# A change to a kernel

A Trainium2 kernel in raw Bass. Each change is traced through the code before it is run; then its result is given, and at the end why.

## The inputs

From the reference program:

~~~python
kernel_name = 'mk_gnn_resnorm_d2_gnn_r32_3a46ba'
~~~

The reference program's inputs, by name, type and shape:

~~~text
x: float32 [50000, 160]
src: int32 [25000]
dst: int32 [25000]
edge_attr_16: float32 [25000, 16]
edge_attr_4: float32 [25000, 4]
edge_attr_64: float32 [25000, 64]
node_vec1: float32 [50000, 1]
L0_gnn_lin1_ws: float32 [64, 64]
L0_gnn_lin1_wv: float32 [32, 32]
L0_gnn_fc_w1: float32 [64, 64]
L0_gnn_fc_w2: float32 [64, 224]
L0_gnn_sc_ws: float32 [64, 96]
L0_gnn_sc_wv: float32 [32, 32]
L0_gnn_lin2_ws: float32 [96, 96]
L0_gnn_lin2_wv: float32 [128, 32]
L1_gnn_Wfc1: float32 [16, 64]
L1_gnn_Wfc2: float32 [64, 192]
L1_gnn_Wsc0: float32 [64, 64]
L1_gnn_Wsc1: float32 [32, 32]
L1_gnn_Wl1_0: float32 [64, 64]
L1_gnn_Wl1_1: float32 [32, 32]
L1_gnn_Wl2_s: float32 [96, 64]
L1_gnn_Wl2_v: float32 [96, 32]
L1_gnn_Wa: float32 [96, 1]
~~~

## The kernel

This version passes the check below. Parts that the changes do not touch are left out, as marked.

~~~python
import math
import numpy as np
import concourse.bass as bass
from concourse import mybir
from contextlib import ExitStack
F32 = mybir.dt.float32
I32 = mybir.dt.int32
ALU = mybir.AluOpType
ACT = mybir.ActivationFunctionType
P = 128
N, E = 50000, 25000
S, V = 64, 32
D = S + 3 * V
M = S + 2 * V
PAIR = 2 * P
NP = -(-E // PAIR)
T = 4
GROUP = T * P
NG = -(-N // GROUP)
N_PAD = NG * GROUP
ROWS = N_PAD + PAIR
# ... lines 22 to 24 left out
LAYERS = [
    dict(R=64, W=224, SO=96, SG=96, ROW=192, cross=True),
    dict(R=16, W=192, SO=65, SG=64, ROW=162, cross=False),
]
PACK = [("fc1_0", 2 * H), ("fc1_1", 2 * H), ("fc2_0", 224), ("fc2_1", 384),
        ("lin1_m0", M), ("lin1_m1", M), ("lin1_z0", 2 * V), ("lin1_z1", 2 * V),
# ... lines 31 to 37 left out
def wait_count(eng, sem, n):
    if not isinstance(n, int) or n > 0:
        eng.wait_ge(sem, n)
def run_stages(eng, base, count, depth, stages, unroll=4):
    assert (count - depth) % unroll == 0
    for k in range(base, base + depth):
        for lag, f in stages:
            if k - lag >= base:
                f(k - lag, k - lag - base, (k - lag) % unroll)
    with eng.Fori(base + depth, base + count - unroll + 1, unroll) as i:
        for r in range(unroll):
            for lag, f in stages:
                f(i + (r - lag), i + (r - lag - base), (base + depth + r - lag) % unroll)
    for k in range(base + count, base + count + depth):
# ... lines 52 to 57 stand in the diff
    return (j - turn) * (per // ring) + per
# ... lines 59 to 64 stand in the diff
def program(nc, A, out):
    ctx = ExitStack()
    with ctx:
        def sb(name, shape, dt=F32):
            return ctx.enter_context(nc.sbuf_tensor(name, shape, dt))
        def two(name, shape, dt=F32):
            return [sb(f"{name}{u}", shape, dt) for u in range(2)] * (RING // 2)
        def four(name, shape, dt=F32):
            return [sb(f"{name}{u}", shape, dt) for u in range(4)] * (RING // 4)
        def eight(name, shape, dt=F32):
            return [sb(f"{name}{u}", shape, dt) for u in range(RING)]
        def sem(name):
            return ctx.enter_context(nc.semaphore(name))
# ... lines 78 to 81 left out
        x1_rows = dram("x1_rows", (N_PAD, D))
        base_rows = dram("base_rows", (N_PAD, D))
        table = [dram(f"table{l}", (ROWS, LAYERS[l]["ROW"])) for l in range(2)]
        ident = sb("ident", [P, P])
        weights = sb("weights", [P, PACKED])
        def packed(name, rows=P):
            return weights[0:rows, PLACE[name]]
# ... lines 89 to 97 left out
        zeros = sb("zeros", [P, 16 * 192])
        earlier = sb("earlier", [P, PAIR])
        spare_row = sb("spare_row", [P, NP, 2])
        spare_i = sb("spare_i", [P, NP, 2], I32)
        minus_half = sb("minus_half", [P, 2 * T])
        dst_all = sb("dst_all", [P, NP * 2], I32)
        attr_all = sb("attr_all", [P, NP * 2, 6])
        ea_all = sb("ea_all", [P, NP * 2, 6])
        row_all = sb("row_all", [P, NP * 2], I32)
        dst_f = sb("dst_f", [P, NP * 2])
        to_spare = sb("to_spare", [P, NP * 2])
# ... lines 109 to 115 stand in the diff
        xz = two("xz", [P, 2, V])
        hidT = two("hidT", [P, P])
        hs = two("hs", [P, 2, D + 2 * V])
        mid = two("mid", [P, 2, 352])
        midT = two("midT", [P, 6, P])
        msg = [two(f"msg{l}_", [P, 2, LAYERS[l]["ROW"]]) for l in range(2)]
# ... lines 122 to 128 stand in the diff
        dot = two("dot", [P, 2, V])
        is_later = two("is_later", [P, 2])
        step = two("step", [P, 2])
        junk = sb("junk", [P, 3 * P])
# ... lines 133 to 145 stand in the diff
            sb(n, [P, 2 * T]) for n in ("apart", "apart2", "var_in", "var4", "half_rstd")]
        both = sb("both", [P, 2 * T, 2])
        minus_and_two = sb("minus_and_two", [P, 2, 2 * T])
        norm2 = [sb(f"norm{h}", [P, 2, 2 * T]) for h in range(RING // 2)]
        shift = [norm2[u // 2][:, 0, u % 2 * T:(u % 2 + 1) * T] for u in range(RING)]
        rstd = [norm2[u // 2][:, 1, u % 2 * T:(u % 2 + 1) * T] for u in range(RING)]
        y = four("y", [P, T, D])
        small2 = [sb(f"small{h}", [P, 4, 2, T]) for h in range(RING // 2)]
        W1 = LAYERS[1]["ROW"]
        tab1_2 = [w[:, :, 0:T * W1].rearrange("p g (t c) -> p g t c", c=W1) for w in tab2]
# ... lines 156 to 159 left out
        xgT_ps = bank(0, 384).rearrange("p (k e) -> p k e", k=3)
        hidT_ps = bank(1)[:, 384:512]
        h_ps = bank(1, 2 * D).rearrange("p (t c) -> p t c", t=2)
        w_ps = [ps[:, 1024:2048].rearrange("p (t c) -> p t c", t=2)[:, :, 0:LAYERS[0]["W"]],
                bank(2, 2 * LAYERS[1]["W"]).rearrange("p (t c) -> p t c", t=2)]
        midT_ps = bank(4, 768).rearrange("p (k e) -> p k e", k=6)
        o_ps = [bank(6, 2 * (L["SO"] + 128)).rearrange("p (t c) -> p t c", t=2) for L in LAYERS]
        sum_ps = [bank(7, 2 * L["ROW"]).rearrange("p (t c) -> p t c", t=2) for L in LAYERS]
# ... lines 168 to 170 left out
        x0_ps = [rows_of(4 + 2 * u, D) for u in range(2)]
        x1T_ps = bank(5, 2 * P)
        z1T_ps = bank(5)[:, 2 * P:3 * P]
        n1_ps = bank(3, 2 * D).rearrange("p (t c) -> p t c", t=2)
        n0_ps, x0_ps = [b * (RING // 2) for b in (n0_ps, x0_ps)]
        s_w = sem("weights_loaded")
        s_all = sem("edge_arrays_loaded")
        s_fill = sem("weights_cleared")
# ... lines 179 to 185 stand in the diff
        s_drow = sem4("dst_row_loaded")
        s_gather = [sem(f"rows_gathered{u}") for u in range(RING)]
        s_scat = sem4("sums_scattered")
        s_sptick = sem("sp_waited")
        s_atick = sem("act_waited")
        s_dtick = sem("dve_waited")
        s_xz = sem("z_gathered_together")
        s_xgT = sem("xg_turned")
# ... lines 194 to 199 left out
        s_ea = sem("edge_attr_scaled")
# ... lines 201 to 219 left out
        s_sumsb = sem("pair_sums_copied")
# ... lines 221 to 264 left out
        for l in range(2):
            SG = LAYERS[l]["SG"]
            v32 = 1 / math.sqrt(32.0)
            scales += [(lin1_m[l][:, 0:S], 1 / 8), (lin1_m[l][:, S:M], v32), (lin1_z[l][:, :], v32),
                       (self_m[l][:, 0:SG], 1 / 8), (self_m[l][:, SG:SG + 2 * V], v32), (self_z[l][:, :], v32)]
        def planes(ap):
            return ap.rearrange("p t (i c) -> p t i c", c=V)
        block = ctx.enter_context(nc.Block())
        @block.sync
        def _(sp):
            sp.dma_start(src_all[:, :], A["src_col"]).then_inc(s_src, 16)
            sp.dma_start(weights[:, :], A["weights"]).then_inc(s_w, 16)
            sp.dma_start(dst_all[:, :], A["dst_col"]).then_inc(s_all, 16)
            sp.dma_start(attr_all[:, :, :].rearrange("p a b -> p (a b)"), A["attr6"]).then_inc(s_all, 16)
# ... lines 279 to 308 stand in the diff
                    sp.sem_inc(s_sptick, 1)
                    sp.dma_start(x1g[v][:, :, :].rearrange("p t c -> p (t c)"),
                                 x1_rows[bass.ds(m * GROUP, GROUP), :].rearrange("(p t) c -> p (t c)", t=T)).then_inc(s_x1[v], 32)
                def store_base(g, m, u):
                    v = u % 4
                    sp.wait_ge(s_z1, 2 * (g + 1 - NG))
                    sp.dma_start(base_rows[bass.ds(m * GROUP, GROUP), :].rearrange("(p t) c -> p (t c)", t=T),
                                 x1g[v][:, :, :].rearrange("p t c -> p (t c)")).then_inc(s_bstore[v], 16)
                assert NP == NG
                if l == 1:
# ... lines 319 to 326 stand in the diff
                    sp.dma_start(xzT[u][:, :], A["xzT"][bass.ds(m, 1)].rearrange("a k n -> k (a n)")).then_inc(s_nxT[u], 16)
                def load_base(g, m, u):
                    wait_count(sp, s_res, g - 7)
                    sp.sem_inc(s_sptick, 1)
                    sp.dma_start(x1g[u][:, :, :].rearrange("p t c -> p (t c)"),
                                 base_rows[bass.ds(m * GROUP, GROUP), :].rearrange("(p t) c -> p (t c)", t=T)).then_inc(s_base[u], 16)
                def load_table(g, m, u):
                    if isinstance(m, int) and m == 0:
                        for v in range(4):
                            sp.wait_ge(s_scat[v], stored((l + 1) * NP, v, 32))
# ... lines 337 to 341 left out
                    sp.dma_start(tab2[u // 2][:, u % 2, 0:T * W],
                                 table[l][bass.ds(m * GROUP, GROUP), :].rearrange("(p t) c -> p (t c)", t=T)).then_inc(s_nx[u], 16)
                def store_last():
                    to = x1_rows if l == 0 else out
                    for m in range(NG - SHARED, NG):
                        u = (l * NG + m) % RING
                        sp.wait_ge(s_y, l * NG + m + 1)
                        sp.wait_ge(s_yrest, SHARED * l + m - (NG - SHARED) + 1)
                        sp.dma_start(to[m * GROUP:(m + 1) * GROUP, :].rearrange("(p t) c -> p (t c)", t=T),
                                     y[u][:, :, :].rearrange("p t c -> p (t c)")).then_inc(s_store[u], 16)
                if l == 0:
# ... lines 353 to 362 stand in the diff
                sp.wait_ge(s_store[u], stored(2 * NG, u))
        @block.gpsimd
        def _(pool):
            nc.gpsimd.memset(ident[:, :], 0.0)
            nc.gpsimd.memset(earlier[:, :], 1.0)
            nc.gpsimd.memset(minus_half[:, :], -0.5)
            nc.gpsimd.memset(minus_and_two[:, :, :], 2.0)
            nc.gpsimd.iota(spare_i[:, :, :], pattern=[[0, NP], [P, 2]], base=N_PAD, channel_multiplier=1).then_inc(s_step, 1)
            pool.wait_ge(s_step, 1)
            nc.gpsimd.affine_select(out=ident[:, :], in_=ident[:, :], compare_op=ALU.not_equal, fill=1.0,
                                    base=0, pattern=[[-1, P]], channel_multiplier=1)
            nc.gpsimd.affine_select(out=earlier[:, P:PAIR], in_=earlier[:, P:PAIR], compare_op=ALU.is_gt, fill=0.0,
                                    base=0, pattern=[[-1, P]], channel_multiplier=1)
            nc.gpsimd.tensor_copy(spare_row[:, :, :], spare_i[:, :, :]).then_inc(s_pconst, 1)
# ... lines 377 to 389 stand in the diff
                    if l == 0:
                        pool.wait_ge(s_row, j + 1)
# ... lines 392 to 414 stand in the diff
                    h = u // 2
                    st = stats2[h][:, :, :, :].rearrange("p g t s -> p (g t) s")
                    tt, ts = nc.gpsimd.tensor_tensor, nc.gpsimd.tensor_scalar
                    pool.wait_ge(s_bn, g + 1)
                    tt(apart[:, :], st[:, :, 1], st[:, :, 4], ALU.subtract)
                    tt(both[:, :, :], st[:, :, 1:3], st[:, :, 4:6], ALU.add).then_inc(s_p1, 2)
                    pool.wait_ge(s_p1, g + 1)
                    tt(apart2[:, :], apart[:, :], apart[:, :], ALU.mult)
                    ts(var_in[:, :], both[:, :, 1], 4.0 / D, 4.0 * EPS, ALU.mult, ALU.add).then_inc(s_p2, 2)
                    ts(minus_and_two[:, 0, :], both[:, :, 0], -1.0, None, ALU.mult)
                    pool.wait_ge(s_p2, g + 1)
                    tt(var4[:, :], var_in[:, :], apart2[:, :], ALU.add).then_inc(s_p3, 2)
# ... lines 427 to 429 left out
                    tt(norm2[h][:, :, :], minus_and_two[:, :, :], half_rstd[:, :].unsqueeze(1).to_broadcast([P, 2, 2 * T]),
                       ALU.mult).then_inc(s_shift, 2)
                def factor(g, m, u):
# ... lines 433 to 438 left out
                    tt(q[:, 1, :, :], a_all[:, bass.ds(m - 1, 2), :], q[:, 1, :, :], ALU.mult).then_inc(s_q3, 2)
# ... lines 440 to 443 left out
                def tanh_argument(g, m, u):
# ... lines 445 to 448 left out
                    half = half_a[:, bass.ds(m, 1), :].rearrange("p g t -> p (g t)").unsqueeze(2).to_broadcast([P, T, V])
                    nc.gpsimd.tensor_tensor(gate[u][:, :, :], tab[u][:, :, S:96], half, ALU.mult).then_inc(s_arg, 1)
                def gated_half(g, m, u):
# ... lines 452 to 455 left out
                    nc.gpsimd.tensor_tensor(planes(res[u][:, b, S:D]), planes(tab[u][:, b, 96:192]),
                                            gate[u][:, b, :].unsqueeze(2).to_broadcast([P, T // 2, 3, V]), ALU.mult).then_inc(s_fhalf, 1)
                if l == 0:
                    run_stages(pool, 0, NG, 18, [(3, gated_half), (0, tanh_argument), (6, powers)], RING)
                else:
                    run_stages(pool, NG, NG, 10, [(0, factor), (5, powers)], RING)
        @block.tensor
        def _(pe):
            mm, turn = nc.tensor.matmul, nc.tensor.transpose
            pe.wait_ge(s_scaled, 1)
            pe.wait_ge(s_pconst, 1)
            for l in range(2):
                L = LAYERS[l]
                SO, R2 = L["SO"], 2 * L["R"]
                def turn_x(j, m, u):
                    pe.wait_ge(s_gather[u], landed(j, u, RING, 32))
# ... lines 472 to 478 stand in the diff
                    wait_count(pe, s_hidsb, j)
                    mm(hidT_ps, fc1[l][:, :], attrT[u][:, :], start=True, stop=True).then_inc(s_hid, 1)
                def first_map(j, m, u):
                    pe.wait_ge(s_xgTsb, j + 1)
                    wait_count(pe, s_hs, j)
                    pe.wait_ge(s_hidsb, j + 1)
                    for t in range(2):
                        mm(h_ps[:, t, 0:M], xgT[u][:, t, :], lin1_m[l][:, :], start=True, stop=True)
                    mm(h_ps[:, :, M:D], xgT[u][:, 2, :], lin1_z[l][:, :], start=True, stop=True).then_inc(s_h, 1)
                def edge_weights(j, m, u):
# ... lines 489 to 496 left out
                def turn_mid(j, m, u):
                    pe.wait_ge(s_mid, j + 1)
                    wait_count(pe, s_midTsb, j)
                    for c in range(2):
                        for t in range(2):
                            last = turn(midT_ps[:, 2 * c + t, :], mid[u][:, t, c * P:(c + 1) * P], ident[:, :])
                    if L["cross"]:
                        for t in range(2):
                            last = turn(midT_ps[0:96, 4 + t, :], mid[u][:, t, 256:352], ident[:, :])
                    last.then_inc(s_midT, 1)
                def second_map(j, m, u):
# ... lines 508 to 519 left out
                def sum_pair(j, m, u):
# ... lines 521 to 523 left out
                    wait_count(pe, s_sumsb, j)
                    mm(sum_ps[l][:, 0, :], same0[u][:, :], msg[l][u][:, 0, :], start=True, stop=False)
                    mm(sum_ps[l][:, 0, :], same1[u][:, 0:P], msg[l][u][:, 1, :], start=False, stop=True)
                    mm(sum_ps[l][:, 1, :], same1[u][:, P:PAIR], msg[l][u][:, 1, :], start=True, stop=True).then_inc(s_sum, 1)
                def turn1(g, b, u):
                    v = u % 4
                    pe.wait_ge(s_x1[v], landed(g, first_of(v, 4), 4, 32))
                    pe.wait_ge(s_x1z, g + 1 - NG)
                    wait_count(pe, s_nTsb, 2 * (g - NG) + b)
                    for t in range(2):
                        last = turn(x1T_ps[:, t * P:(t + 1) * P], x1g[v][:, 2 * b + t, 0:M], ident[:, :])
                    if b == 0:
                        last = turn(z1T_ps, x1z[v][:, :, :], ident[:, :])
                    last.then_inc(s_nT, 1)
                def nodes1(g, b, u):
# ... lines 539 to 541 left out
                    for t in range(2):
                        q = slice((2 * b + t) * P, (2 * b + t + 1) * P)
                        mm(n1_ps[:, t, 0:M], xT[v][:, q], self_m[1][:, :], start=True, stop=True)
                    mm(n1_ps[:, :, M:D], z1T[v][:, :], self_z[1][:, b * 2 * V:(b + 1) * 2 * V], start=True, stop=True).then_inc(s_n1, 1)
# ... lines 546 to 548 left out
                    turn1(g, 1, u)
                def nodes1a(g, m, u):
                    nodes1(g, 0, u)
                def nodes1b(g, m, u):
                    nodes1(g, 1, u)
                if l == 1:
                    pe.wait_ge(s_added, NG)
                    for _ in range(2 * WARM):
# ... lines 557 to 568 stand in the diff
                    o = n0_ps[u]
                    for t in range(T):
                        mm(o[:, t, 0:160], xT[u][:, t * P:(t + 1) * P], self_m[0][:, :], start=True, stop=True)
                    for b in range(2):
                        last = mm(o[:, 2 * b:2 * b + 2, 160:192], zT[u][:, :], self_z[0][:, b * 2 * V:(b + 1) * 2 * V],
                                  start=True, stop=True)
                    last.then_inc(s_np, 1)
                def turn_back(g, m, u):
                    wait_count(pe, s_res, g - 1)
                    for t in range(T):
                        turn(x0_ps[u][:, t, 0:M], xT[u][:, t * P:(t + 1) * P], ident[:, :])
                    for b in range(2):
                        q = slice(b * 2 * V, (b + 1) * 2 * V)
                        last = turn(x0_ps[u][:, 2 * b:2 * b + 2, M:D], zT[u][q, :], ident[q, q])
                    last.then_inc(s_xb, 1)
                if l == 0:
                    pe.wait_ge(s_sumsb, NP)
                    for _ in range(WARM):
                        mm(ps[:, 0:512], ident[:, :], zeros[:, 0:512], start=True, stop=True)
                    run_stages(pe, 0, NG, 10, [(0, nodes0), (3, turn_back)], RING)
        @block.scalar
        def _(act):
            copy = nc.scalar.copy
            for l in range(2):
                L = LAYERS[l]
                SO, W = L["SO"], L["ROW"]
                def copy_h(j, m, u):
                    act.wait_ge(s_h, j + 1)
                    if not (isinstance(j, int) and j == (l + 1) * NP - 1):
                        act.wait_ge(s_hid, j + 2)
                    wait_count(act, s_mid, j - 1)
                    copy(hs[u][:, :, 0:D], h_ps[:, :, :])
                    copy(hs[u][:, :, D:D + 2 * V], h_ps[:, :, S:S + 2 * V]).then_inc(s_hs, 1)
                def hidden_act(j, m, u):
                    act.wait_ge(s_hid, j + 1)
                    wait_count(act, s_wd, j - 1)
                    nc.scalar.activation(hidT[u][:, :], hidT_ps, ACT.Silu).then_inc(s_hidsb, 1)
# ... lines 606 to 612 stand in the diff
                    copy(xgT[u][:, 0:2, :], xgT_ps[:, 0:2, :])
                    copy(xgT[u][0:2 * V, 2, :], xgT_ps[0:2 * V, 2, :]).then_inc(s_xgTsb, 1)
                def copy_message(j, m, u):
                    act.wait_ge(s_o, j + 1)
                    wait_count(act, s_sum, j - 1)
                    copy(msg[l][u][:, :, 0:SO], o_ps[l][:, :, 0:SO]).then_inc(s_ms, 1)
                def copy_midT(j, m, u):
                    act.wait_ge(s_midT, j + 1)
                    wait_count(act, s_o, j - 1)
                    last = copy(midT[u][:, 0:4, :], midT_ps[:, 0:4, :])
                    if L["cross"]:
                        last = copy(midT[u][0:96, 4:6, :], midT_ps[0:96, 4:6, :])
# ... lines 625 to 632 stand in the diff
                    wait_count(act, s_nT, 2 * (g - 1 - NG))
                    copy(x1z[v][:, :, :], x1g[v][:, :, M:D]).then_inc(s_x1z, 1)
                def copy_nT(g, b, u):
                    v = u % 4
                    act.wait_ge(s_nT, 2 * (g - NG) + b + 1)
                    wait_count(act, s_n1, 2 * (g - NG - 3) + b)
                    last = copy(xT[v][:, 2 * b * P:2 * (b + 1) * P], x1T_ps)
                    if b == 0:
                        last = copy(z1T[v][:, :], z1T_ps)
                    last.then_inc(s_nTsb, 1)
                def copy_nTa(g, m, u):
                    copy_nT(g, 0, u)
# ... lines 645 to 656 stand in the diff
                    for t in range(T):
                        a = a_all[:, bass.ds(m, 1), t:t + 1].rearrange("p g t -> p (g t)")
                        last = nc.scalar.activation(res[u][:, t, 0:S], tab[u][:, t, 0:S], ACT.Silu, scale=a)
                    last.then_inc(s_silu, 1)
                    act.wait_ge(s_arg, g + 1)
                    nc.scalar.activation(gate[u][:, :, :], gate[u][:, :, :], ACT.Tanh).then_inc(s_gate, 1)
                def normalise(g, m, u):
                    act.wait_ge(s_shift, g + 1)
                    wait_count(act, s_store[u], landed(g - 4, u % 4, 4))
                    for t in range(T // 2 if shared(m) else T):
                        last = nc.scalar.activation(y[u][:, t, :], res[u][:, t, :], ACT.Identity,
                                                    scale=rstd[u][:, t:t + 1], bias=shift[u][:, t:t + 1])
                    last.then_inc(s_y, 1)
                def store(g, m, u):
# ... lines 671 to 675 left out
                    act.dma_start(to[bass.ds(m * GROUP, GROUP), :].rearrange("(p t) c -> p (t c)", t=T),
                                  y[u][:, :, :].rearrange("p t c -> p (t c)")).then_inc(s_store[u], 16)
                run_stages(act, l * NG, NG, 10 if l else 18, ([(8, normalise), (9, store), (0, gates)] if l == 0 else [(9, store), (8, normalise)]), RING)
        @block.vector
        def _(dve):
            tt, stt = nc.vector.tensor_tensor, nc.vector.scalar_tensor_tensor
            nc.vector.memset(zeros[:, :], 0.0).then_inc(s_fill, 1)
# ... lines 683 to 691 left out
            nc.vector.tensor_scalar(half_a[:, :, :], a_all[:, :, :], 0.5, None, ALU.mult).then_inc(s_half, 1)
            nc.vector.tensor_copy(dst_f[:, :], dst_all[:, :]).then_inc(s_dstf, 1)
            dve.wait_ge(s_dstf, 1)
            tt(to_spare[:, :], spare_row[:, :, :].rearrange("p j t -> p (j t)"), dst_f[:, :], ALU.subtract).then_inc(s_tsp, 1)
            dve.wait_ge(s_tsp, 1)
            for l in range(2):
                L = LAYERS[l]
                SO = L["SO"]
# ... lines 700 to 706 stand in the diff
                    if l == 0:
                        dve.wait_ge(s_ea, j + 1)
                    wait_count(dve, s_midT, j - 1)
                    h, w, o = hs[u], w_ps[l], mid[u]
                    hv = h[:, :, S:D + 2 * V].rearrange("p t (i c) -> p t i c", c=V)
                    def comp(k):
                        return ea_all[:, bass.ds(m * 2, 2), k:k + 3].unsqueeze(3).to_broadcast([P, 2, 3, V])
                    def e0(t):
                        return ea_all[:, bass.ds(m * 2 + t, 1), 0:1].rearrange("p a b -> p (a b)")
# ... lines 716 to 720 left out
                    last = tt(dot[u][:, :, :], prod[u][:, :, 0:V], prod[u][:, :, V:2 * V], ALU.add)
# ... lines 722 to 727 left out
                    tt(dot[u][:, :, :], dot[u][:, :, :], prod[u][:, :, 2 * V:3 * V], ALU.add).then_inc(s_dot2, 1)
                    if L["cross"]:
                        tt(crossA[u][:, :, :], crossA[u][:, :, :], crossB[u][:, :, :], ALU.subtract).then_inc(s_cross, 1)
                    for t in range(2):
                        stt(o[:, t, 96:192].rearrange("p (i c) -> p i c", c=V), hv[:, t, 0:3, :], e0(t),
                            w[:, t:t + 1, 128:160].to_broadcast([P, 3, V]), ALU.mult, ALU.mult)
                    dve.wait_ge(s_dot2, j + 1)
                    last = tt(o[:, :, S:S + V], dot[u][:, :, :], w[:, :, 160:192], ALU.mult)
                    if L["cross"]:
                        dve.wait_ge(s_cross, j + 1)
                        last = tt(planes(o[:, :, 256:352]), planes(crossA[u][:, :, :]),
                                  w[:, :, 192:224].unsqueeze(2).to_broadcast([P, 2, 3, V]), ALU.mult)
                    last.then_inc(s_mid, 1)
                def message_vectors(j, m, u):
                    dve.wait_ge(s_ms, j + 1)
                    wait_count(dve, s_sum, j - 1)
                    e1 = ea_all[:, bass.ds(m * 2, 2), 1:4].unsqueeze(3).to_broadcast([P, 2, 3, V])
                    p32 = o_ps[l][:, :, SO + 3 * V:SO + 4 * V].unsqueeze(2).to_broadcast([P, 2, 3, V])
                    tt(planes(pe1[u][:, :, :]), p32, e1, ALU.mult).then_inc(s_pe1, 1)
                def message_sum(j, m, u):
                    dve.wait_ge(s_pe1, j + 1)
                    tt(msg[l][u][:, :, SO:SO + 3 * V], pe1[u][:, :, :], o_ps[l][:, :, SO:SO + 3 * V], ALU.add).then_inc(s_mv, 1)
                def compare(j, m, u):
                    dve.wait_ge(s_drow[u], landed(j, u % 4, 4))
                    wait_count(dve, s_sum, j - 3)
                    def dst(t):
                        return dst_f[:, bass.ds(m * 2 + t, 1)]
# ... lines 755 to 764 left out
                def step_rows(j, m, u):
                    dve.wait_ge(s_later, j + 1)
                    tt(step[u][:, :], is_later[u][:, :], to_spare[:, bass.ds(m * 2, 2)], ALU.mult).then_inc(s_stepd, 1)
                def choose_rows(j, m, u):
                    dve.wait_ge(s_stepd, j + 1)
                    at = bass.ds(m * 2, 2)
                    tt(row_all[:, at], step[u][:, :], dst_f[:, at], ALU.add).then_inc(s_row, 1)
                def add_self(g, m, b, u):
                    v = u % 4
                    dve.wait_ge(s_n1, 2 * (g - NG) + b + 1)
                    for t in range(2):
                        a = a_all[:, bass.ds(m, 1), 2 * b + t:2 * b + t + 1].rearrange("p g t -> p (g t)")
                        last = stt(x1g[v][:, 2 * b + t, :], n1_ps[:, t, :], a, x1g[v][:, 2 * b + t, :], ALU.mult, ALU.add)
                    last.then_inc(s_z1, 1)
                def add_self_a(g, m, u):
                    add_self(g, m, 0, u)
# ... lines 781 to 792 stand in the diff
                        last = nc.vector.memset(attrT[u][:, :], 0.0)
                    last.then_inc(s_attr0, 1)
                def add_table(g, m, u):
                    dve.wait_ge(s_np, g + 1)
                    dve.wait_ge(s_nx[u], landed(g, u, RING))
                    tt(tab[u][:, :, :], n0_ps[u], tab[u][:, :, :], ALU.add).then_inc(s_added, 1)
                def scale_gates(g, m, u):
                    dve.wait_ge(s_gate, g + 1)
                    half = half_a[:, bass.ds(m, 1), :].rearrange("p g t -> p (g t)").unsqueeze(2).to_broadcast([P, T, V])
                    stt(gate[u][:, :, :], gate[u][:, :, :], 1.0, half, ALU.add, ALU.mult).then_inc(s_scgate, 1)
                def gated0(g, m, u):
# ... lines 804 to 806 left out
                    tt(planes(res[u][:, a, S:D]), planes(tab[u][:, a, 96:192]),
                       gate[u][:, a, :].unsqueeze(2).to_broadcast([P, T // 2, 3, V]), ALU.mult).then_inc(s_f, 1)
                def residual0(g, m, u):
# ... lines 810 to 815 left out
                    tt(res[u][:, :, :], res[u][:, :, :], x0_ps[u], ALU.add).then_inc(s_res, 1)
                def normalise_rest(g, m, u):
                    if shared(m):
                        dve.wait_ge(s_shift, g + 1)
                        dve.wait_ge(s_store[u], landed(g - 4, u % 4, 4))
                        for t in range(T // 2, T):
                            last = nc.vector.tensor_scalar(y[u][:, t, :], res[u][:, t, :], rstd[u][:, t:t + 1], shift[u][:, t:t + 1],
                                                           ALU.mult, ALU.add)
                        last.then_inc(s_yrest, 1)
                def mean_factor(g, m, u):
# ... lines 826 to 829 left out
                    for v in (u - 1, u):
                        dve.wait_ge(s_nx[v], landed(g + v - u, v, RING))
# ... lines 832 to 834 left out
                def table_row1(g, m, u):
                    dve.wait_ge(s_base[u], landed(g, first_of(u, RING), RING))
                    dve.wait_ge(s_q5, g + 1 - NG)
                    wait_count(dve, s_y, g - 7)
                    for t in range(T):
                        last = stt(res[u][:, t, :], tab1[u][:, t, 1:161], small2[u // 2][:, 3, u % 2, t:t + 1], x1g[u][:, t, :],
                                   ALU.mult, ALU.add)
                    last.then_inc(s_res, 1)
                def stats_of(g, m, u):
                    dve.wait_ge(s_res, g + 1)
                    wait_count(dve, s_shift, g - 6 - u % 2)
                    for t in range(T):
                        last = nc.vector.bn_stats(stats[u][:, t, :], res[u][:, t, :])
                    last.then_inc(s_bn, 1)
                if l == 0:
                    run_stages(dve, 0, NG, 18, [(2, scale_gates), (0, add_table), (2, gated0), (4, residual0), (5, stats_of), (7, normalise_rest)], RING)
                else:
                    run_stages(dve, NG, NG, 10, [(0, mean_factor), (3, stats_of), (2, table_row1), (7, normalise_rest)], RING)
def weights_of(g):
    w = np.zeros((P, PACKED), np.float32)
# ... lines 855 to 857 left out
    for l, (w1, w2, l1s, l1v, scs, scv) in enumerate([
            ("L0_gnn_fc_w1", "L0_gnn_fc_w2", "L0_gnn_lin1_ws", "L0_gnn_lin1_wv", "L0_gnn_sc_ws", "L0_gnn_sc_wv"),
            ("L1_gnn_Wfc1", "L1_gnn_Wfc2", "L1_gnn_Wl1_0", "L1_gnn_Wl1_1", "L1_gnn_Wsc0", "L1_gnn_Wsc1")]):
        R, SG, SO = LAYERS[l]["R"], LAYERS[l]["SG"], LAYERS[l]["SO"]
# ... lines 862 to 882 left out
def kernel(**inputs):
# ... lines 884 to 888 left out
    padded = np.zeros((N_PAD, D), x.dtype)
    padded[:N] = planar
    turned = padded.reshape(NG, P, T, D).transpose(0, 3, 2, 1).reshape(NG, D, GROUP)
    a_node = np.zeros(N_PAD, a.dtype)
    a_node[:N] = a[:, 0]
    def edges(v, fill=0):
        p = np.full((NP * PAIR,) + v.shape[1:], fill, v.dtype)
        p[:E] = v
        return p.reshape((NP, 2, P) + v.shape[1:])
    src, dst = edges(g["src"]), edges(g["dst"], N)
    attr = edges(g["edge_attr_4"])[..., [0, 1, 2, 3, 1, 2]]
    arrays = {
        "x_rows": np.concatenate([planar, a], 1),
        "xzT": np.concatenate([turned[:, :M], turned[:, M:].reshape(NG, V, T, P).transpose(0, 2, 1, 3).reshape(NG, T * V, P)], 2),
        "a_node": a_node.reshape(NG, P, T).transpose(1, 0, 2).reshape(P, NG * T),
        "src_col": src.transpose(2, 0, 1).reshape(P, NP * 2),
        "weights": weights_of(g),
        "dst_col": dst.transpose(2, 0, 1).reshape(P, NP * 2),
        "dst_row": dst.reshape(NP, PAIR),
        "attr6": attr.transpose(2, 0, 1, 3).reshape(P, NP * 12),
        "attrT0": edges(g["edge_attr_64"]).transpose(0, 1, 3, 2).reshape(NP, 128, P),
        "attrT1": edges(g["edge_attr_16"]).transpose(0, 1, 3, 2).reshape(NP, 32, P),
# ... lines 911 to 915 left out
    out = nc.dram_tensor("out_rows", (N_PAD, D), F32, kind="ExternalOutput").ap()
# ... lines 917 to 920 left out
~~~

## The check

Each version is built for the chip and then run in the instruction-level simulator with its race detector on. The run must end, and the outputs must be finite and agree with the reference within bounds. A version can fail by a data race, a semaphore race, a deadlock, NaN or inf, wrong values, a read of memory that it has not written, or a refusal by the build. The simulator fills memory that was never written with NaN and refuses most reads of bytes that still belong to an earlier tile.

## Change 1, to the kernel above

~~~diff
--- before.py
+++ after.py
@@ -52,6 +52,11 @@
         for lag, f in stages:
             if k - lag < base + count:
                 f(k - lag, k - lag - base, (k - lag) % unroll)
+def run_pairs(base, stages):
+    for k in range(base, base + NP + max(lag for lag, _ in stages)):
+        for lag, f in stages:
+            if base <= k - lag < base + NP:
+                f(k - lag, k - lag - base, (k - lag) % RING)
 def first_of(u, ring):
     return NG + (u - NG) % ring
 def landed(j, turn, ring, per=16):
@@ -59,6 +64,16 @@
 def stored(n, turn, per=16):
     return per * len(range(turn, n, 4))
 RING = 8
+RES_SLOTS, X1_SLOTS = 15, 7
+XG_RING = RING + RES_SLOTS + X1_SLOTS
+SUM_RING = 16
+CLEARS0 = 25
+def lead(l, n):
+    return min(NP, 38 + n * 60 // 90 if l == 0 else 16 + n * 9 // 10)
+def clears0_by(m):
+    return 4 if m < 4 else min(CLEARS0, 4 + 2 * (m - 3))
+def clears1_by(m):
+    return max(0, min(NG, (m - 13) * NG // 82))
 SHARED = 7
 def shared(m):
     return isinstance(m, int) and m >= NG - SHARED
@@ -109,7 +124,14 @@
         a_all = sb("a_all", [P, NG, T])
         half_a = sb("half_a", [P, NG, T])
         src_all = sb("src_all", [P, NP * 2], I32)
-        xg = [sb(f"xg{u}", [P, 2, D + 1]) for u in range(RING)]
+        res_all = sb("res_all", [P, RING * T * D])
+        x1g_all = sb("x1g_all", [P, RING * T * D])
+        tab_all = sb("tab_all", [P, RING * T * 192])
+        def slots(ap, n):
+            w = 2 * (D + 1)
+            return [ap[:, k * w:(k + 1) * w].rearrange("p (t c) -> p t c", t=2) for k in range(n)]
+        xg = ([sb(f"xg{u}", [P, 2, D + 1])[:, :, :] for u in range(RING)] + slots(res_all[:, :], RES_SLOTS) +
+              slots(x1g_all[:, 4 * T * D:RING * T * D], X1_SLOTS))
         attrT = eight("attrT", [P, P])
         dst_row = four("dst_row", [P, PAIR], I32)
         xgT = two("xgT", [P, 3, P])
@@ -122,7 +144,7 @@
         pe1 = two("pe1", [P, 2, 3 * V])
         same0 = four("same0", [P, P])
         same1 = four("same1", [P, PAIR])
-        sums = four("sums", [P, 2, 192])
+        sums = [tab_all[:, k * 384:(k + 1) * 384].rearrange("p (t c) -> p t c", t=2) for k in range(SUM_RING)]
         prod = two("prod", [P, 2, 3 * V])
         crossA = two("crossA", [P, 2, 3 * V])
         crossB = two("crossB", [P, 2, 3 * V])
@@ -133,13 +155,13 @@
         xzT = eight("xzT", [P, GROUP + P])
         xT = [w[0:M, 0:GROUP] for w in xzT]
         zT = [w[0:T * V, GROUP:GROUP + P] for w in xzT]
-        x1g = eight("x1g", [P, T, D])
+        x1g = [x1g_all[:, u * T * D:(u + 1) * T * D].rearrange("p (t c) -> p t c", t=T) for u in range(RING)]
         x1z = two("x1z", [P, T, V])
         z1T = four("z1T", [P, P])
-        tab2 = [sb(f"tab{h}", [P, 2, T * 192]) for h in range(RING // 2)]
+        tab2 = [tab_all[:, h * 2 * T * 192:(h + 1) * 2 * T * 192].rearrange("p (g c) -> p g c", g=2) for h in range(RING // 2)]
         tab = [tab2[u // 2][:, u % 2, :].rearrange("p (t c) -> p t c", t=T) for u in range(RING)]
         gate = four("gate", [P, T, V])
-        res = eight("res", [P, T, D])
+        res = [res_all[:, u * T * D:(u + 1) * T * D].rearrange("p (t c) -> p t c", t=T) for u in range(RING)]
         stats2 = [sb(f"stats{h}", [P, 2, T, 6]) for h in range(RING // 2)]
         stats = [stats2[u // 2][:, u % 2, :, :] for u in range(RING)]
         apart, apart2, var_in, var4, half_rstd = [
@@ -179,7 +201,8 @@
         s_scaled = sem("weights_scaled")
         s_pconst = sem("pool_constants_made")
         s_step = sem("constants_step")
-        s_zero = [sem(f"table{l}_zeroed") for l in range(2)]
+        s_zero0 = [sem(f"table0_zeroed{k}") for k in range(4)]
+        s_zero1 = sem("table1_zeroed")
         s_src = sem("src_loaded")
         s_attr = [sem(f"attr_loaded{u}") for u in range(RING)]
         s_attr0 = sem("attr_cleared")
@@ -279,30 +302,35 @@
             sp.dma_start(a_all[:, :, :].rearrange("p g t -> p (g t)"), A["a_node"]).then_inc(s_all, 16)
             for l in range(2):
                 base = l * NP
-                def load_attr(j, m, u, early=False):
-                    if l == 0 and isinstance(m, int) and 4 <= m < RING and not early:
-                        return
+                def load_attr(j, m):
                     wait_count(sp, s_hid, j - 7)
                     R2 = 2 * LAYERS[l]["R"]
-                    sp.dma_start(attrT[u][0:R2, :], A[f"attrT{l}"][bass.ds(m, 1)].rearrange("a k e -> k (a e)")).then_inc(s_attr[u], 16)
+                    sp.dma_start(attrT[j % RING][0:R2, :], A[f"attrT{l}"][m:m + 1].rearrange("a k e -> k (a e)")).then_inc(
+                        s_attr[j % RING], 16)
+                def load_attrs(j, m, u):
+                    if m == 0:
+                        for k in range(4):
+                            load_attr(j + k, k)
+                    if m + 4 < NP:
+                        load_attr(j + 4, m + 4)
                 def load_dst_row(j, m, u):
                     wait_count(sp, s_same, j - 3)
                     sp.dma_start(dst_row[u][:, :], A["dst_row"][bass.ds(m, 1), :].partition_broadcast(P)).then_inc(s_drow[u], 16)
                 def clear_table0(j, m, u):
-                    if isinstance(m, int) and m == 3:
-                        for k in range(4, RING):
-                            load_attr(k, k, k, early=True)
+                    if m == 3:
                         sp.wait_ge(s_fill, 1)
+                    if m >= 3:
                         W0 = LAYERS[0]["ROW"]
-                        for k in range(25):
+                        for k in range(clears0_by(m - 1) if m > 3 else 0, clears0_by(m)):
+                            if k >= 4:
+                                sp.wait_ge(s_zero0[k % 4], 16 * (k // 4))
                             n = min(2048, ROWS - k * 2048)
                             sp.dma_start(table[0][k * 2048:k * 2048 + n, :].rearrange("(p r) c -> p (r c)", p=P),
-                                         zeros[:, 0:n // P * W0]).then_inc(s_zero[0], 16)
+                                         zeros[:, 0:n // P * W0]).then_inc(s_zero0[k % 4], 16)
                 def clear_table1(j, m, u):
-                    if not (isinstance(m, int) and m >= NP - 8):
-                        sp.wait_ge(s_scat[u % 4], landed(j, u % 4, 4, 32))
-                    sp.dma_start(table[1][bass.ds(m * GROUP, GROUP), :].rearrange("(p t) c -> p (t c)", t=T),
-                                 zeros[:, 0:T * LAYERS[1]["ROW"]]).then_inc(s_zero[1], 16)
+                    for k in range(clears1_by(m - 1), clears1_by(m)):
+                        sp.dma_start(table[1][k * GROUP:(k + 1) * GROUP, :].rearrange("(p t) c -> p (t c)", t=T),
+                                     zeros[:, 0:T * LAYERS[1]["ROW"]]).then_inc(s_zero1, 16)
                 def load_x1(g, m, u):
                     v = u % 4
                     wait_count(sp, s_bstore[v], landed(g - 4, first_of(v, 4), 4))
@@ -319,8 +347,8 @@
                     sp.wait_ge(s_attr0, 1)
                     for u in range(4):
                         sp.wait_ge(s_store[u], stored(NG, u))
-                run_stages(sp, base, NP, 10, [(0, load_attr), (0, load_dst_row)] +
-                           ([(0, clear_table0), (8, clear_table1)] if l == 0 else [(4, store_base), (0, load_x1)]), RING)
+                run_pairs(base, [(0, load_attrs), (0, load_dst_row)] +
+                          ([(0, clear_table0), (0, clear_table1)] if l == 0 else [(4, store_base), (0, load_x1)]))
                 W = LAYERS[l]["ROW"]
                 def load_turned(g, m, u):
                     wait_count(sp, s_xb, g - 7)
@@ -353,10 +381,11 @@
                     run_stages(sp, 0, NG, 10, [(0, load_turned), (1, load_table)], RING)
                     store_last()
                     sp.dma_start(table[1][N_PAD:ROWS, :].rearrange("(p t) c -> p (t c)", p=P),
-                                 zeros[:, 0:2 * LAYERS[1]["ROW"]]).then_inc(s_zero[1], 16)
+                                 zeros[:, 0:2 * LAYERS[1]["ROW"]]).then_inc(s_zero1, 16)
                 else:
                     for u in range(4):
                         sp.wait_ge(s_bstore[u], landed(2 * NG - 4 + (u - 2 * NG) % 4, first_of(u, 4), 4))
+                    sp.wait_ge(s_xgT, 2 * NP)
                     run_stages(sp, NG, NG, 10, [(0, load_base), (2, load_table)], RING)
                     store_last()
             for u in range(4):
@@ -377,13 +406,15 @@
             for l in range(2):
                 rows, width = (A["x_rows"], D + 1) if l == 0 else (x1_rows, D)
                 def gather(j):
-                    wait_count(pool, s_xgT, j - RING + 1)
+                    wait_count(pool, s_xgT, j - XG_RING + 1)
                     if l == 0:
-                        wait_count(pool, s_ea, j - RING + 1)
+                        wait_count(pool, s_ea, j - XG_RING + 1)
+                    if j >= RING:
+                        pool.wait_ge(s_gather[j % RING], landed(j - RING, j % RING, RING, 32))
                     for t in range(2):
                         at = (j - l * NP) * 2 + t
                         pool.indirect_dma_start(
-                            out=xg[j % RING][:, t, 0:width], out_offset=None, in_=rows,
+                            out=xg[j % XG_RING][:, t, 0:width], out_offset=None, in_=rows,
                             in_offset=bass.IndirectOffsetOnAxis(ap=src_all[:, at:at + 1], axis=0)).then_inc(s_gather[j % RING], 16)
                 def scatter(j):
                     pool.wait_ge(s_sumsb, j + 1)
@@ -392,23 +423,26 @@
                     if j > 0:
                         pool.wait_ge(s_scat[(j - 1) % 4], landed(j - 1, (j - 1) % 4, 4, 32))
                     if j == l * NP:
-                        pool.wait_ge(s_zero[l], 16 * (25 if l == 0 else NG + 1))
+                        if l == 0:
+                            for k in range(4):
+                                pool.wait_ge(s_zero0[k], 16 * len(range(k, CLEARS0, 4)))
+                        else:
+                            pool.wait_ge(s_zero1, 16 * (NG + 1))
                     W = LAYERS[l]["ROW"]
                     for t in range(2):
                         at = (j - l * NP) * 2 + t
                         pool.indirect_dma_start(
                             out=table[l], out_offset=bass.IndirectOffsetOnAxis(ap=row_all[:, at:at + 1], axis=0),
-                            in_=sums[j % 4][:, t, 0:W], in_offset=None, compute_op=ALU.add).then_inc(s_scat[j % 4], 16)
+                            in_=sums[j % SUM_RING][:, t, 0:W], in_offset=None, compute_op=ALU.add).then_inc(s_scat[j % 4], 16)
                 if l == 0:
                     pool.wait_ge(s_src, 16)
                 else:
                     for u in range(4):
                         pool.wait_ge(s_store[u], stored(NG, u))
-                for k in range(l * NP, (l + 1) * NP + RING):
-                    if k < (l + 1) * NP:
-                        gather(k)
-                    if k - RING >= l * NP:
-                        scatter(k - RING)
+                for n in range(NP):
+                    for k in range(lead(l, n - 1) if n else 0, lead(l, n)):
+                        gather(l * NP + k)
+                    scatter(l * NP + n)
                 def powers(g, m, u):
                     if u % 2 == 0:
                         return
@@ -472,7 +506,7 @@
                     pe.wait_ge(s_xz, j + 1)
                     wait_count(pe, s_xgTsb, j)
                     for t in range(2):
-                        turn(xgT_ps[:, t, :], xg[u][:, t, 0:M], ident[:, :])
+                        turn(xgT_ps[:, t, :], xg[j % XG_RING][:, t, 0:M], ident[:, :])
                     turn(xgT_ps[0:2 * V, 2, :], xz[u][:, :, :], ident[:, :]).then_inc(s_xgT, 1)
                 def hidden(j, m, u):
                     pe.wait_ge(s_attr[u], landed(j, u, RING))
@@ -557,12 +591,12 @@
                         mm(ps[:, 0:512], ident[:, :], zeros[:, 0:512], start=True, stop=True)
                     pe.wait_ge(s_res, NG)
                 if l == 0:
-                    run_stages(pe, 0, NP, 10, [(1, first_map), (0, hidden), (1, edge_weights), (0, turn_x),
-                                               (3, second_map), (2, turn_mid), (5, sum_pair)], RING)
+                    run_pairs(0, [(1, first_map), (0, hidden), (1, edge_weights), (0, turn_x),
+                                               (3, second_map), (2, turn_mid), (5, sum_pair)])
                 else:
-                    run_stages(pe, NP, NP, 10, [(1, first_map), (0, hidden), (1, edge_weights), (2, nodes1a), (0, turn_x),
+                    run_pairs(NP, [(1, first_map), (0, hidden), (1, edge_weights), (2, nodes1a), (0, turn_x),
                                                 (1, turn1a), (3, second_map), (2, turn_mid), (1, turn1b),
-                                                (2, nodes1b), (5, sum_pair)], RING)
+                                                (2, nodes1b), (5, sum_pair)])
                 def nodes0(g, m, u):
                     pe.wait_ge(s_nxT[u], landed(g, u, RING))
                     wait_count(pe, s_added, g - 1)
@@ -606,7 +640,7 @@
                 def copy_z(j, m, u):
                     act.wait_ge(s_gather[u], landed(j, u, RING, 32))
                     wait_count(act, s_xgT, j - 1)
-                    copy(xz[u][:, :, :], xg[u][:, :, M:D]).then_inc(s_xz, 1)
+                    copy(xz[u][:, :, :], xg[j % XG_RING][:, :, M:D]).then_inc(s_xz, 1)
                 def copy_xT(j, m, u):
                     act.wait_ge(s_xgT, j + 1)
                     wait_count(act, s_h, j - 1)
@@ -625,8 +659,9 @@
                     last.then_inc(s_midTsb, 1)
                 def copy_sums(j, m, u):
                     act.wait_ge(s_sum, j + 1)
-                    wait_count(act, s_scat[u % 4], landed(j - 4, u % 4, 4, 32))
-                    copy(sums[u][:, :, 0:W], sum_ps[l][:, :, :]).then_inc(s_sumsb, 1)
+                    if j >= SUM_RING:
+                        act.wait_ge(s_scat[j % 4], landed(j - SUM_RING, j % 4, 4, 32))
+                    copy(sums[j % SUM_RING][:, :, 0:W], sum_ps[l][:, :, :]).then_inc(s_sumsb, 1)
                 def copy_z1(g, m, u):
                     v = u % 4
                     act.wait_ge(s_x1[v], landed(g, first_of(v, 4), 4, 32))
@@ -645,12 +680,12 @@
                 def copy_nTb(g, m, u):
                     copy_nT(g, 1, u)
                 if l == 0:
-                    run_stages(act, 0, NP, 10, [(0, copy_z), (1, copy_h), (0, hidden_act), (0, copy_xT),
-                                                (3, copy_message), (2, copy_midT), (5, copy_sums)], RING)
+                    run_pairs(0, [(0, copy_z), (1, copy_h), (0, hidden_act), (0, copy_xT),
+                                                (3, copy_message), (2, copy_midT), (5, copy_sums)])
                 else:
-                    run_stages(act, NP, NP, 10, [(0, copy_z), (1, copy_h), (0, hidden_act), (0, copy_xT),
+                    run_pairs(NP, [(0, copy_z), (1, copy_h), (0, hidden_act), (0, copy_xT),
                                                  (1, copy_nTa), (3, copy_message), (2, copy_midT), (0, copy_z1),
-                                                 (1, copy_nTb), (5, copy_sums)], RING)
+                                                 (1, copy_nTb), (5, copy_sums)])
                 def gates(g, m, u):
                     act.wait_ge(s_added, g + 1)
                     wait_count(act, s_y, g - 7)
@@ -700,7 +735,7 @@
                 def scale_attr(j, m, u):
                     dve.wait_ge(s_gather[u], landed(j, u, RING, 32))
                     at = bass.ds(m * 2, 2)
-                    a = xg[u][:, :, D:D + 1].to_broadcast([P, 2, 6])
+                    a = xg[j % XG_RING][:, :, D:D + 1].to_broadcast([P, 2, 6])
                     tt(ea_all[:, at, :], attr_all[:, at, :], a, ALU.mult).then_inc(s_ea, 1)
                 def products(j, m, u):
                     dve.wait_ge(s_hs, j + 1)
@@ -781,12 +816,12 @@
                 def add_self_b(g, m, u):
                     add_self(g, m, 1, u)
                 if l == 0:
-                    run_stages(dve, 0, NP, 10, [
+                    run_pairs(0, [
                         (4, message_vectors), (0, scale_attr), (2, compare), (4, message_sum), (2, mark_later),
-                        (1, products), (2, step_rows), (3, choose_rows)], RING)
+                        (1, products), (2, step_rows), (3, choose_rows)])
                 else:
-                    run_stages(dve, NP, NP, 10, [
-                        (4, message_vectors), (2, compare), (4, message_sum), (2, add_self_a), (1, products), (2, add_self_b)], RING)
+                    run_pairs(NP, [
+                        (4, message_vectors), (2, compare), (4, message_sum), (2, add_self_a), (1, products), (2, add_self_b)])
                 if l == 0:
                     dve.wait_ge(s_hid, NP)
                     for u in range(RING):
~~~

### Trace

1. The diff, in order.
- `run_pairs` is a fully unrolled driver over NP pairs. New constants are XG_RING = 8+15+7 = 30, SUM_RING 16, CLEARS0 25, `lead`, `clears0_by` and `clears1_by`.
- `res_all`, `x1g_all` and `tab_all` replace separate tensors. 15 gather slots alias res, 7 alias x1g[4..7], and 16 sums slots alias tab.
- `s_zero` becomes four `s_zero0` and one `s_zero1`.
- SP: attr loads run four ahead, clears are paced, and a wait on s_xgT precedes `load_base`.
- Pool: gather ring 30, a new s_gather wait, and gathers issued by `lead`.
- PE, ACT and DVE index `xg[j % XG_RING]`. `copy_sums` waits 16 back.

2. Sizes: NP = 98, NG = 98, D = 160, T*D = 640. A slot is 2*161 = 322 words. res_all has 5120 words against 15*322 = 4830. The x1g tail has 2560 against 7*322 = 2254. tab_all has 8*768 = 6144 = 16*384 exactly. The aliases stay in bounds. SBUF shrinks by the four old sums buffers, and semaphores grow by three. All new operands are column slices of SBUF tensors with partitions in dim 0, as the Trainium skill's SBUF page requires.

3. Does `run_pairs` reproduce the old indices? For k from base to base+98+lag-1 it passes (k-lag, k-lag-base, (k-lag)%8). The old middle used (base+10+r-lag)%8 with i stepping by 8, which is equal. j is now an int everywhere, so `j % XG_RING` selects a list element.

4. Attr loads: m=0 issues j..j+3, then j+4; m=93 issues 97. `load_attr(j+4)` waits s_hid ≥ j-3, so hidden(j-4), the earlier user of that slot, has finished. The s_attr counts still match `landed`, with one load per pair. At layer 1 the first load follows the s_attr0 wait.

5. Table 0 clears: m=3 issues k=0..3 after s_fill; m=4 issues 4 and 5; m=13 ends at 24; m=14 issues k=24 with n = 50432-49152 = 1280 rows, 10 per partition. k=24 waits s_zero0[0] ≥ 96, the six earlier completions. The final waits are 112, 96, 96, 96, which match 7+6+6+6 clears. All 50432 rows are covered.

6. Table 1 clears: `clears1_by(m)` is 0 until m=14, where it is 98//82 = 1. At m=97 it is min(98, 84*98//82 = 100) = 98. With the spare-row clear this gives 99 completions, the waited 16*(NG+1). Was the removed s_scat wait protecting data? It ordered scatters into table 0, while these DMAs write table 1 and read `zeros`, whose fill SP has waited for. Nothing else touches table 1 that early.

7. Gather counting: gather 8 waits s_gather[0] ≥ (8-8-0)*4+32 = 32. Gather 37 (u=5) waits (29-5)*4+32 = 128, four earlier pairs. The Trainium skill's DMA page warns that two DMAs in flight on one semaphore can fill each other's count. Here gather j-8 has wholly landed before j is issued, and within a pair the consumer waits for all 32. A consumer's later wait cannot be met by the wrong pair.

8. Gather slot reuse: gather 30 waits s_xgT ≥ 1 and s_ea ≥ 1, so pair 0's PE and DVE reads are over. ACT `copy_z` precedes s_xgT through s_xz. Gather 98 takes slot 8, in res. Pool first waits for every s_store of layer 0. Those follow `normalise` and `normalise_rest`, the last res readers. DVE's scale_attr reads precede products by the s_ea wait and so precede those stores.

9. Layer 0 node phase writes res: ACT `gates` waits s_added, which DVE raises after its pair work and after s_np from PE; PE began that phase after s_sumsb ≥ 98. All xg readers are past. Layer 1 pair phase: `load_x1` uses x1g[u % 4], never 4..7, where slots 23..29 lie. Before `load_base` fills x1g[4..7], SP waits s_xgT ≥ 196. `table_row1` writes res after s_base, so it sits behind the same wait.

10. sums over tab: `load_table` in each layer waits at m=0 on all four s_scat totals, stored(98 or 196, v, 32), so the scatter DMAs have finished reading. At layer 1, copy_sums(98) writes slot 2. ACT has already passed s_shift ≥ 98, which follows bn_stats of the last res, built from tab. PE in addition waits s_res ≥ NG before any s_sum of layer 1. Lines 804–806 and 810–815 of the residual chain are left out, but the printed s_f and s_fhalf increments feed it.

11. copy_sums(16) waits s_scat[0] ≥ (0-0)*8+32 = 32, that is scatter 0. copy_sums(97) waits (81-1)*8+32 = 672 on s_scat[1], scatter 81 being the 21st of its turn: 21*32 = 672. Scatters are serialized by the j-1 wait, so no other increment can meet it.

12. Can Pool block before a gather that scatter n needs? copy_sums(n) stands at ACT stage n+5, behind copy_z(n+5); PE sum_pair(n) likewise follows turn_x(n+5). So lead(l,n) ≥ min(98, n+6) is needed. Layer 1: n=91 gives 16+81 = 97 against 97; n=92 gives 16+82 = 98 against 98, tight yet enough. n=80 gives 88 against 86. Layer 0: n=0 gives 38; n=89 gives 97 against 95; n=92 is capped at 98. Of a later pair than its own, `copy_h` asks for s_hid only, at most of pair n+5, which needs an attr load and no gather.

13. Opposite direction: gather 37 before scatter 0 needs s_xgT ≥ 8. copy_sums is free until 16, so stages reach about 20. For general n, layer 0 needs pair 7+2n/3 turned while ACT can run to stage n+20. Layer 1 needs fewer. Scatter 0 needs SP to reach m=14, where s_hid ≥ 11 and s_same ≥ 11 are asked; both come without a scatter. No cycle.

14. SP layer 1 order: store_base(k-4) waits s_z1 for k-4, produced at PE and DVE stage k-2. dst_row and attr for that stage are already issued, and x1 for k-2 too. load_x1(98) asks (94-98)*4+16 = 0, skipped. No hang.

15. NaN through aliasing: each gather slot is written 0:161 or 0:160 before reading, and layer 1 never reads column 160. sums are written 0:W, and scatter reads 0:W. tab is reloaded by DMA before add_table. Nothing unwritten is read.

16. Weighing: no fault emerged. The riskiest access is load_base over x1g[4..7], closed by `sp.wait_ge(s_xgT, 2 * NP)`. The tightest count is lead(1, 91) = 97, which just suffices. The forecast is a pass, with leftover doubt in omitted lines and the unrolled program's size.

Verdict before the run: it passes the check (chance of passing: 85 in 100).

### Result

The version passed the check. It also gave the right result on a Trainium2 chip.

## Why change 1 passed

A near version failed with a semaphore race:

~~~text
SemaphoreRace: SP (I-79) waits for semaphore $106 table0_zeroed >= 16, which can be met by SP (I-70) (incremented it to 16) and also by SP (I-73) (incremented it to 64): on hardware the wait may pass after either.
~~~

From that version to this one:

~~~diff
--- before.py
+++ after.py
@@ -202,5 +202,6 @@
         s_pconst = sem("pool_constants_made")
         s_step = sem("constants_step")
-        s_zero = [sem(f"table{l}_zeroed") for l in range(2)]
+        s_zero0 = [sem(f"table0_zeroed{k}") for k in range(4)]
+        s_zero1 = sem("table1_zeroed")
         s_src = sem("src_loaded")
         s_attr = [sem(f"attr_loaded{u}") for u in range(RING)]
@@ -323,12 +324,12 @@
                         for k in range(clears0_by(m - 1) if m > 3 else 0, clears0_by(m)):
                             if k >= 4:
-                                sp.wait_ge(s_zero[0], 16 * (k - 3))
+                                sp.wait_ge(s_zero0[k % 4], 16 * (k // 4))
                             n = min(2048, ROWS - k * 2048)
                             sp.dma_start(table[0][k * 2048:k * 2048 + n, :].rearrange("(p r) c -> p (r c)", p=P),
-                                         zeros[:, 0:n // P * W0]).then_inc(s_zero[0], 16)
+                                         zeros[:, 0:n // P * W0]).then_inc(s_zero0[k % 4], 16)
                 def clear_table1(j, m, u):
                     for k in range(clears1_by(m - 1), clears1_by(m)):
                         sp.dma_start(table[1][k * GROUP:(k + 1) * GROUP, :].rearrange("(p t) c -> p (t c)", t=T),
-                                     zeros[:, 0:T * LAYERS[1]["ROW"]]).then_inc(s_zero[1], 16)
+                                     zeros[:, 0:T * LAYERS[1]["ROW"]]).then_inc(s_zero1, 16)
                 def load_x1(g, m, u):
                     v = u % 4
@@ -381,5 +382,5 @@
                     store_last()
                     sp.dma_start(table[1][N_PAD:ROWS, :].rearrange("(p t) c -> p (t c)", p=P),
-                                 zeros[:, 0:2 * LAYERS[1]["ROW"]]).then_inc(s_zero[1], 16)
+                                 zeros[:, 0:2 * LAYERS[1]["ROW"]]).then_inc(s_zero1, 16)
                 else:
                     for u in range(4):
@@ -423,5 +424,9 @@
                         pool.wait_ge(s_scat[(j - 1) % 4], landed(j - 1, (j - 1) % 4, 4, 32))
                     if j == l * NP:
-                        pool.wait_ge(s_zero[l], 16 * (25 if l == 0 else NG + 1))
+                        if l == 0:
+                            for k in range(4):
+                                pool.wait_ge(s_zero0[k], 16 * len(range(k, CLEARS0, 4)))
+                        else:
+                            pool.wait_ge(s_zero1, 16 * (NG + 1))
                     W = LAYERS[l]["ROW"]
                     for t in range(2):
~~~

The easiest place to break was the pacing of table 0's clears on SP. Clears k = 0 to 3 are issued together, and each later one waits for the clear four before it.

The near version used one semaphore: `sp.wait_ge(s_zero[0], 16 * (k - 3))`. At k = 4 that asks for 16 while four clears are in flight. The message says the wait for `table0_zeroed >= 16` can be met by I-70, which raised it to 16, or by I-73, which raised it to 64. These are likely clears 0 and 3.

The message reflects the checker's rule: a threshold must not be reachable by an increment that the wait did not count, unless that increment is ordered after the wait or after the increments that it counted. The Trainium skill's DMA page gives the chip side: engine completions of several DMAs mix on a shared semaphore, so each in-flight slot needs its own.

This version waits `sp.wait_ge(s_zero0[k % 4], 16 * (k // 4))`. Before clear k, that semaphore has had exactly k // 4 clears, and the wait asks for all of them. So each semaphore has at most one clear in flight, and clear 24 asks for 96 after six.

Pool then asks for 112, 96, 96 and 96, the full totals of 7 + 6 + 6 + 6 = 25 clears. `s_zero1` may hold many clears in flight because its only wait asks for all 99 completions.

The trace in hindsight. The forecast was right. Step 5 has the deciding counts: "k=24 waits s_zero0[0] ≥ 96, the six earlier completions", and the four totals. It tests counts and coverage only. It never asks whether another clear in flight could meet the wait, though step 7 raises exactly that question for the gathers. The near version's fault is therefore closed by the numbers but not named.

Step 10 leaned partly on the left-out residual lines. The run settles that doubt, and also step 16's doubts over omitted lines and the size of the unrolled program. The load over `x1g[4..7]`, called riskiest in step 16, is closed by the quoted `s_xgT` wait. No run shows the kernel without it.

To carry over. When a change paces a stream of DMAs by waiting on partial counts, check for each wait that every increment issued so far on that semaphore is needed to reach the threshold, or is ordered after those that are. Several DMAs may share a semaphore in flight if the only wait asks for their full total.
